# Pairwise-distance layer of the four-layer graph stack: norm product moved from VectorE to GpSimd, clip moved into ScalarE, pipeline one unit deeper

A Trainium2 kernel in raw Bass, reviewed for correctness before it was run.

## The reference

~~~python
import numpy as np
import jax
import jax.numpy as jnp
def _softmax(x, axis=-1):
    return jax.nn.softmax(x, axis=axis)
def _gelu(x):
    return jax.nn.gelu(x, approximate=True)
def _silu(x):
    return jax.nn.silu(x)
def _sigmoid(x):
    return jax.nn.sigmoid(x)
def _layernorm(x, axis=-1, eps=1e-05):
    m = jnp.mean(x, axis=axis, keepdims=True)
    v = jnp.var(x, axis=axis, keepdims=True)
    return (x - m) / jnp.sqrt(v + eps)
def _scatter_add(tgt, idx, src, axis=0):
    return tgt.at[idx].add(src)
def _segment_sum(src, seg, n):
    return jax.ops.segment_sum(src, seg, n)
kernel_name = 'mk_adj_preln_d4_adj_r2_6950bc'
def setup_inputs(seed: int=0):
    np.random.seed(seed)
    _w = jnp.asarray
    def _rec_inputs():
        import jax
        import jax.numpy as jnp
        _gk = jax.random.key(seed)
        x = -0.000929 + 1 * jax.random.normal(jax.random.fold_in(_gk, 1), (3327, 64), jnp.float32)
        _a = jax.random.bernoulli(jax.random.fold_in(_gk, 2), 0.00480914, (3327, 3327))
        _a = jnp.logical_or(_a, jnp.swapaxes(_a, -1, -2))
        _a = jnp.logical_or(_a, jnp.eye(3327, dtype=bool))
        _af = _a.astype(jnp.float32)
        adj = _af
        return (x, adj)
    x, adj = _rec_inputs()
    def _L0_gnn_setup():
        import jax, jax.numpy as jnp
        import numpy as np
        N, D_IN, D_OUT = (8192, 64, 64)
        AVG_DEG = 32.0
        L2_EPS = 1e-12
        key = jax.random.key(seed)
        kx, ka, kw, kb = jax.random.split(key, 4)
        X = jax.random.normal(kx, (N, D_IN), dtype=jnp.float32)
        adj = (jax.random.uniform(ka, (N, N)) < AVG_DEG / N).astype(jnp.float32)
        bound = 1.0 / np.sqrt(2 * D_IN)
        W = jax.random.uniform(kw, (2 * D_IN, D_OUT), dtype=jnp.float32, minval=-bound, maxval=bound)
        b = jax.random.uniform(kb, (D_OUT,), dtype=jnp.float32, minval=-bound, maxval=bound)
        return {'X': X, 'adj': adj, 'W': W, 'b': b}
    _L0_gnn_all = _L0_gnn_setup()
    _L0_gnn_in = {k: v for k, v in _L0_gnn_all.items() if k in ('W', 'b')}
    del _L0_gnn_all
    def _L1_gnn_setup():
        import jax, jax.numpy as jnp
        import numpy as np
        N, D, H = (8192, 64, 128)
        GAIN = 0.2
        key = jax.random.key(seed)
        ks = jax.random.split(key, 6)
        X = jax.random.normal(ks[0], (N, D), dtype=jnp.float32)
        t = jax.random.uniform(ks[1], (1,), dtype=jnp.float32)
        Wt = jax.random.uniform(ks[2], (N, N), dtype=jnp.float32)
        B = GAIN * jnp.eye(D, dtype=jnp.float32) + 0.01 * jax.random.normal(ks[3], (D, D), dtype=jnp.float32)
        W1 = jax.random.normal(ks[4], (D + 1, H), dtype=jnp.float32) * (1.0 / np.sqrt(D + 1))
        b1 = jnp.zeros((H,), dtype=jnp.float32)
        W2 = jax.random.normal(ks[5], (H, D), dtype=jnp.float32) * (1.0 / np.sqrt(H))
        b2 = jnp.zeros((D,), dtype=jnp.float32)
        return {'X': X, 't': t, 'Wt': Wt, 'B': B, 'W1': W1, 'b1': b1, 'W2': W2, 'b2': b2}
    _L1_gnn_all = _L1_gnn_setup()
    _L1_gnn_in = {k: v for k, v in _L1_gnn_all.items() if k in ('t', 'B', 'W1', 'b1', 'W2', 'b2')}
    del _L1_gnn_all
    def _L2_gnn_setup():
        import jax, jax.numpy as jnp
        import numpy as np
        CURV = 1.0
        MIN_NORM = 1e-15
        TANH_CLIP = 1.0 - 1e-05
        def _mobius_add(x, y, c):
            x2 = jnp.sum(x * x, axis=-1, keepdims=True)
            y2 = jnp.sum(y * y, axis=-1, keepdims=True)
            xy = jnp.sum(x * y, axis=-1, keepdims=True)
            num = (1.0 + 2.0 * c * xy + c * y2) * x + (1.0 - c * x2) * y
            den = 1.0 + 2.0 * c * xy + c ** 2 * x2 * y2
            return num / jnp.maximum(den, MIN_NORM)
        def _logmap(x, y, c):
            sub = _mobius_add(-x, y, c)
            sub_norm = jnp.maximum(jnp.linalg.norm(sub, axis=-1, keepdims=True), MIN_NORM)
            x2 = jnp.sum(x * x, axis=-1, keepdims=True)
            lam_x = 2.0 / jnp.maximum(1.0 - c * x2, MIN_NORM)
            sqrt_c = jnp.sqrt(c)
            arg = jnp.clip(sqrt_c * sub_norm, 0.0, TANH_CLIP)
            return 2.0 / (sqrt_c * lam_x) * jnp.arctanh(arg) * sub / sub_norm
        def _expmap(x, v, c):
            v_norm = jnp.maximum(jnp.linalg.norm(v, axis=-1, keepdims=True), MIN_NORM)
            x2 = jnp.sum(x * x, axis=-1, keepdims=True)
            lam_x = 2.0 / jnp.maximum(1.0 - c * x2, MIN_NORM)
            sqrt_c = jnp.sqrt(c)
            second = jnp.tanh(sqrt_c * lam_x * v_norm / 2.0) * v / (sqrt_c * v_norm)
            return _mobius_add(x, second, c)
        key = jax.random.key(seed)
        k1, k2, k3 = jax.random.split(key, 3)
        N, C_IN, C_OUT = (768, 64, 64)
        x = jax.random.normal(k1, (N, C_IN), dtype=jnp.float32) * 0.03
        adj = (jax.random.uniform(k2, (N, N)) < 0.02).astype(jnp.float32)
        bound = 1.0 / np.sqrt(C_IN)
        weight = jax.random.uniform(k3, (C_IN, C_OUT), dtype=jnp.float32, minval=-bound, maxval=bound)
        bias = jnp.zeros((C_OUT,), dtype=jnp.float32)
        return {'x': x, 'adj': adj, 'weight': weight, 'bias': bias}
    _L2_gnn_all = _L2_gnn_setup()
    _L2_gnn_in = {k: v for k, v in _L2_gnn_all.items() if k in ('weight', 'bias')}
    del _L2_gnn_all
    def _L3_gnn_setup():
        import jax, jax.numpy as jnp
        import numpy as np
        N, D_IN, D_OUT = (4096, 64, 64)
        MAX_NEIGH = 100
        DECAY = 0.5
        key = jax.random.key(seed)
        k1, k2, k3, k4 = jax.random.split(key, 4)
        stdv = 1.0 / np.sqrt(D_OUT)
        inputs = {'input': jax.random.normal(k1, (N, D_IN), dtype=jnp.float32), 'adj': jax.random.randint(k2, (N, N), 0, 2).astype(jnp.float32), 'weight': jax.random.uniform(k3, (D_IN, D_OUT), minval=-stdv, maxval=stdv, dtype=jnp.float32), 'bias': jax.random.uniform(k4, (D_OUT,), minval=-stdv, maxval=stdv, dtype=jnp.float32)}
        return inputs
    _L3_gnn_all = _L3_gnn_setup()
    _L3_gnn_in = {k: v for k, v in _L3_gnn_all.items() if k in ('weight', 'bias')}
    del _L3_gnn_all
    return {'x': x, 'adj': adj, 'L0_gnn_W': _L0_gnn_in['W'], 'L0_gnn_b': _L0_gnn_in['b'], 'L1_gnn_t': _L1_gnn_in['t'], 'L1_gnn_B': _L1_gnn_in['B'], 'L1_gnn_W1': _L1_gnn_in['W1'], 'L1_gnn_b1': _L1_gnn_in['b1'], 'L1_gnn_W2': _L1_gnn_in['W2'], 'L1_gnn_b2': _L1_gnn_in['b2'], 'L2_gnn_weight': _L2_gnn_in['weight'], 'L2_gnn_bias': _L2_gnn_in['bias'], 'L3_gnn_weight': _L3_gnn_in['weight'], 'L3_gnn_bias': _L3_gnn_in['bias']}
def reference(x, adj, L0_gnn_W, L0_gnn_b, L1_gnn_t, L1_gnn_B, L1_gnn_W1, L1_gnn_b1, L1_gnn_W2, L1_gnn_b2, L2_gnn_weight, L2_gnn_bias, L3_gnn_weight, L3_gnn_bias):
    import jax
    import jax.numpy as jnp
    def _L0_gnn_ref(X, adj, W, b):
        import jax, jax.numpy as jnp
        import numpy as np
        N, D_IN, D_OUT = (8192, 64, 64)
        AVG_DEG = 32.0
        L2_EPS = 1e-12
        deg = jnp.clip(jnp.sum(adj, axis=1, keepdims=True) + 1.0, 1.0, None)
        h_neigh = (adj @ X + X) / deg
        concat = jnp.concatenate([X, h_neigh], axis=1)
        z = concat @ W + b
        out = jax.nn.relu(z)
        norm = jnp.linalg.norm(out, axis=1, keepdims=True)
        return out / jnp.maximum(norm, L2_EPS)
    def _L1_gnn_ref(X, t, Wt, B, W1, b1, W2, b2):
        import jax, jax.numpy as jnp
        import numpy as np
        N, D, H = (8192, 64, 128)
        GAIN = 0.2
        n = X.shape[0]
        tcol = jnp.broadcast_to(t.reshape(1, 1), (n, 1))
        h = jnp.tanh(jnp.concatenate([X, tcol], axis=1) @ W1 + b1)
        u_intra = h @ W2 + b2
        XB = X @ B.T
        u_comm = Wt @ XB - jnp.sum(Wt, axis=1, keepdims=True) * XB
        return u_intra + u_comm
    def _L2_gnn_ref(x, adj, weight, bias):
        import jax, jax.numpy as jnp
        import numpy as np
        CURV = 1.0
        MIN_NORM = 1e-15
        TANH_CLIP = 1.0 - 1e-05
        def _mobius_add(x, y, c):
            x2 = jnp.sum(x * x, axis=-1, keepdims=True)
            y2 = jnp.sum(y * y, axis=-1, keepdims=True)
            xy = jnp.sum(x * y, axis=-1, keepdims=True)
            num = (1.0 + 2.0 * c * xy + c * y2) * x + (1.0 - c * x2) * y
            den = 1.0 + 2.0 * c * xy + c ** 2 * x2 * y2
            return num / jnp.maximum(den, MIN_NORM)
        def _logmap(x, y, c):
            sub = _mobius_add(-x, y, c)
            sub_norm = jnp.maximum(jnp.linalg.norm(sub, axis=-1, keepdims=True), MIN_NORM)
            x2 = jnp.sum(x * x, axis=-1, keepdims=True)
            lam_x = 2.0 / jnp.maximum(1.0 - c * x2, MIN_NORM)
            sqrt_c = jnp.sqrt(c)
            arg = jnp.clip(sqrt_c * sub_norm, 0.0, TANH_CLIP)
            return 2.0 / (sqrt_c * lam_x) * jnp.arctanh(arg) * sub / sub_norm
        def _expmap(x, v, c):
            v_norm = jnp.maximum(jnp.linalg.norm(v, axis=-1, keepdims=True), MIN_NORM)
            x2 = jnp.sum(x * x, axis=-1, keepdims=True)
            lam_x = 2.0 / jnp.maximum(1.0 - c * x2, MIN_NORM)
            sqrt_c = jnp.sqrt(c)
            second = jnp.tanh(sqrt_c * lam_x * v_norm / 2.0) * v / (sqrt_c * v_norm)
            return _mobius_add(x, second, c)
        c = CURV
        deg = jnp.maximum(adj.sum(axis=1, keepdims=True), 1e-08)
        w = adj / deg
        log_ij = _logmap(x[:, None, :], x[None, :, :], c)
        agg = jnp.einsum('ij,ijc->ic', w, log_ij)
        transformed = agg @ weight + bias
        origin = jnp.zeros_like(transformed)
        return _expmap(origin, transformed, c)
    def _L3_gnn_ref(input, adj, weight, bias):
        import jax, jax.numpy as jnp
        import numpy as np
        N, D_IN, D_OUT = (4096, 64, 64)
        MAX_NEIGH = 100
        DECAY = 0.5
        support = input @ weight
        mask = (adj != 0).astype(support.dtype)
        rank = jnp.cumsum(mask, axis=1)
        deg = rank[:, -1:]
        k = jnp.minimum(deg, float(MAX_NEIGH))
        pos = rank - (deg - k)
        w = mask * jnp.where(pos > 0, DECAY ** (k - pos), 0.0)
        out = w @ support + bias
        return out
    h = jnp.maximum(_layernorm(x, axis=-1), 0.0)
    x = x + _L0_gnn_ref(h, adj, L0_gnn_W, L0_gnn_b)
    h = jnp.maximum(_layernorm(x, axis=-1), 0.0)
    x = x + _L1_gnn_ref(h, L1_gnn_t, adj, L1_gnn_B, L1_gnn_W1, L1_gnn_b1, L1_gnn_W2, L1_gnn_b2)
    h = jnp.maximum(_layernorm(x, axis=-1), 0.0)
    x = x + _L2_gnn_ref(h, adj, L2_gnn_weight, L2_gnn_bias)
    h = jnp.maximum(_layernorm(x, axis=-1), 0.0)
    x = x + _L3_gnn_ref(h, adj, L3_gnn_weight, L3_gnn_bias)
    return x
_drawn_inputs = setup_inputs
def setup_inputs(seed=0):
    import zlib
    import numpy as np
    out = dict(_drawn_inputs(seed))
    spreads = {'L1_gnn_b1': (0.0, 0.315), 'L1_gnn_b2': (0.0, 0.1), 'L2_gnn_bias': (0.0, 0.329)}
    factors = {}
    for name, (base, spread) in spreads.items():
        noise = np.random.default_rng([zlib.crc32(name.encode()), seed]).standard_normal(out[name].shape)
        drawn = base * np.exp(spread * noise) if base else spread * noise
        out[name] = jnp.asarray(drawn.astype(out[name].dtype))
    for name, factor in factors.items():
        out[name] = (out[name] * factor).astype(out[name].dtype)
    return out
~~~

## The kernel before

This version passed the check below.

Parts that the change does not touch are left out, as marked.

~~~python
import concourse.bass as bass
from concourse import mybir
from contextlib import ExitStack
N = 3327
D = 64
HID = 128
P = 128
NB = 26
NP = NB * P
NC = NB // 2
CW = 2 * P
K2 = D + 2
NW = D + 1
SPL = 3 * D
EXB = 38
UB = (8, 6)
UO = (0, 8)
UT = (2, 8)
HORIZON = 100
EDGE = 16384.0
MIN_NORM = 1e-15
LN_FLOOR = 2.0 ** -63
TANH_CLIP = 1.0 - 1e-05
EPS = 1e-05
L2_EPS = 1e-12
NORM_FLOOR = 2.0 ** -22
def gnn_stack(nc, x, adj_cols, adj_mask, w_self, w_neigh, b0, t1, bt1, w11, b11, w12, b12,
              w_hyp, b_hyp, w_dec, b_dec, out):
    fp32, bf16, i16 = mybir.dt.float32, mybir.dt.bfloat16, mybir.dt.int16
    ALU, ACT = mybir.AluOpType, mybir.ActivationFunctionType
    AX = mybir.AxisListType.X
    ctx = ExitStack()
    with ctx:
        cursor = [(nc.sbuf_base + 63) // 64 * 64]
        def place(name, shape, dt=fp32):
            n = 1
            for s in shape[1:]:
                n *= s
# ... lines 39 to 41 left out
        def sem(name):
            return ctx.enter_context(nc.semaphore(name))
# ... lines 44 to 47 left out
        base = place("base", [P, NB, D])
        small = place("small", [P, 16, 2])
        ones_row = place("ones_row", [1, P])
        rows = place("rows", [P, 2, SPL])
# ... lines 52 to 86 left out
        row_pair = place("row_pair", [P, 2, 2, D])
        lhs_one = place("lhs_one", [K2, 2, P])
        featT = place("featT", [D, 2, CW])
        x2 = place("x2", [P, NB])
        x_b = place("x_b", [P, NB])
        pn = place("pn", [P, 8, NB])
        late = cursor[0]
        assert late <= nc.sbuf_base + 63 + 40000
        xrow = place("xrow", [P, EXB, NW])
        lhs_aug = place("lhs_aug", [K2, NP])
        rhs_aug = place("rhs_aug", [K2, EXB * P])
        x_b_row = place("x_b_row", [P, EXB * P])
        UW = [n * P for n in UB]
        mask = [[place(f"mask{u}{k}", [P, UW[u] + 6 * P]) for k in range(2)] for u in range(2)]
        den = place("den", [P, UW[0]])
        dist = [place(f"dist{u}", [P, UW[u]]) for u in range(2)]
        inv = [place(f"inv{u}", [P, UW[u]]) for u in range(2)]
        nrm = [place(f"nrm{u}", [P, UW[u]]) for u in range(2)]
        gain = [place(f"gain{u}", [P, UW[u]]) for u in range(2)]
        p_dir = [place(f"p_dir{u}", [P, UW[u]]) for u in range(2)]
        p_tr = [place(f"p_tr{u}", [P, 6 * P]) for u in range(2)]
        behind3 = cursor[0]
        s_spl = place("s_spl", [P, NB, SPL], bf16)
        countsT = place("countsT", [NB, NP], bf16)
        later = place("later", [NB, NB, P], bf16)
        adj4 = [place("adj4_0", [P, NB * CW], bf16)]
        assert cursor[0] <= nc.sbuf_usable_end, cursor
        cursor[0] = late
        adj4.append(place("adj4_1", [P, NB * CW], bf16))
        w_exp = [place(f"w_exp{k}", [P, NB, CW], i16) for k in range(2)]
        o_buf = place("o_buf", [P, 2, 2, D])
        post = [place(f"post{k}", [P, NB, D]) for k in range(4)]
        assert cursor[0] <= behind3
        lo = ctx.enter_context(nc.psum_tensor("lo", [P, 2048], fp32))
        hi = ctx.enter_context(nc.psum_tensor("hi", [P, 2048], fp32))
# ... lines 122 to 171 left out
        dist_ready = sem("dist_ready")
        apart = sem("apart")
        prod_ready = sem("prod_ready")
        inv_ready = sem("inv_ready")
        nrm_ready = sem("nrm_ready")
        logs_ready = sem("logs_ready")
        atanh_ready = sem("atanh_ready")
        gain_ready = sem("gain_ready")
        dir_ready = sem("dir_ready")
        turn_ready = sem("turn_ready")
        tr_ready = sem("tr_ready")
        dir_used = sem("dir_used")
        tr_used = sem("tr_used")
# ... lines 185 to 200 left out
        class Chain:
            def __init__(self, eng, s):
                self.eng, self.s, self.n, self.base = eng, s, 0, 0
            def __call__(self, ins):
                ins.then_inc(self.s, 1)
                self.n += 1
                self.eng.wait_ge(self.s, self.base + self.n)
            def turn(self, start, index, steps):
                self.base, self.n = start + index * steps, 0
        def each_pair(eng, body):
            body(0, 0)
            body(1, 1)
            with eng.Fori(2, NC - 1, 2) as c:
                body(c, 0)
                body(c + 1, 1)
            body(NC - 1, 0)
        UNITS = 4 * NC
        GROUP = [(j, min(4, NB - j)) for j in range(0, NB, 4)]
        GROUPS = ((len(GROUP) + 1) // 2, len(GROUP) // 2)
        W_SHIFT = 128.0 * HORIZON - EDGE
        def each_unit(eng, body):
            for t in range(4):
                body(t, t % 2)
            with eng.Fori(1, NC) as s:
                for t in range(4):
                    body(4 * s + t, t % 2)
        def wide(v, n=D):
            return v.unsqueeze(2).broadcast_to([P, v.shape[1], n])
        def pair(t, c):
            return t[:, bass.ds(2 * c, 2)]
        @block.sync
        def _(sp):
            sp.dma_start(x_all[:, :, :], x).then_inc(x_all_loaded, 16)
            for dst, src in ((w0, (w_self, w_neigh, b0)),):
                sp.dma_start(dst[0:D, 0:D], src[0]).then_inc(weights_loaded, 16)
                sp.dma_start(dst[0:D, D:2 * D], src[1]).then_inc(weights_loaded, 16)
                sp.dma_start(dst[D:NW, 0:D], src[2]).then_inc(weights_loaded, 16)
            sp.dma_start(w1b[:, :], bt1).then_inc(weights_loaded, 16)
            sp.dma_start(w1h[:, :], w11[0:D, :]).then_inc(weights_loaded, 16)
            sp.dma_start(t_rows[0:1], w11[D:NW, :]).then_inc(weights_loaded, 16)
            sp.dma_start(t_rows[1:2], b11).then_inc(weights_loaded, 16)
# ... lines 242 to 259 left out
            def load_mask(i, r, u, s):
                if not isinstance(s, int) or s >= 1:
                    sp.wait_ge(tr_ready, 2 * (4 * s + 2 * r + u) - 6)
                at = u * (UW[0] + 6 * P)
                sp.dma_start(mask[u][r][:, :], adj_mask[i, :, at:at + UW[u] + 6 * P]) \
                    .then_inc(mask_loaded[u][r], 16)
            for r in range(2):
# ... lines 267 to 279 left out
        def _(pool):
# ... lines 281 to 305 left out
            pool.wait_ge(z_split, NC)
            next_adj(NC - 2, 1)
            next_adj(NC - 1, 0)
            pool.wait_ge(h2_ready, NC)
            step(pool.memset(pick_b[:, :], 0.0))
            step(pool.affine_select(out=pick_b[:, :], in_=pick_b[:, :], compare_op=ALU.not_equal, fill=1.0,
                                    base=-D, pattern=[[0, P]], channel_multiplier=1))
            pool.affine_select(out=pick_b[:, :], in_=pick_b[:, :], compare_op=ALU.not_equal, fill=-1.0,
                               base=-D - 1, pattern=[[0, P]], channel_multiplier=1).then_inc(late_made, 1)
            step(pool.memset(ident16[:, :], 0.0))
            pool.affine_select(out=ident16[:, :], in_=ident16[:, :], compare_op=ALU.not_equal, fill=1.0,
                               base=0, pattern=[[-1, P]], channel_multiplier=1).then_inc(late_made, 1)
            step(pool.memset(later[:, :, :], 0.0))
            pool.affine_select(out=later[:, :, :], in_=later[:, :, :], compare_op=ALU.is_ge, fill=-128.0,
                               base=0, pattern=[[1, NB], [0, P]], channel_multiplier=-1).then_inc(late_made, 1)
            def product(t, u):
                pool.wait_ge(apart, t + 1)
                if not isinstance(t, int) or t >= 2:
                    pool.wait_ge(gain_ready, t - 1)
                pool.tensor_tensor(inv[u][:, :], den[:, 0:UW[u]], dist[u][:, :], ALU.mult).then_inc(prod_ready, 1)
            def twice_atanh(t, u):
                pool.wait_ge(logs_ready, t + 1)
                pool.tensor_tensor(gain[u][:, :], gain[u][:, :], nrm[u][:, :], ALU.subtract) \
                    .then_inc(atanh_ready, 1)
            def unit(t, u):
                product(t, u)
                if not isinstance(t, int) or t >= 1:
                    twice_atanh(t - 1, 1 - u)
            def load_adj4(c, q):
                pool.dma_start(adj4[q][:, :], adj_cols[c]).then_inc(adj4_loaded[q], 16)
            load_adj4(0, 0)
            each_unit(pool, unit)
            twice_atanh(UNITS - 1, 1)
            pool.wait_ge(tr_used, UNITS)
            load_adj4(1, 1)
            def next_adj4(c, q):
                pool.wait_ge(exps_made[0], GROUPS[0] * (c - 1))
                pool.wait_ge(exps_made[1], GROUPS[1] * (c - 1))
                load_adj4(c, q)
            with pool.Fori(2, NC - 1, 2) as c:
                next_adj4(c, 0)
                next_adj4(c + 1, 1)
            next_adj4(NC - 1, 0)
        @block.scalar
        def _(act):
            step = Chain(act, act_step)
            def root(n, dst, src):
                act.wait_ge(var_ready, n + 1)
# ... lines 354 to 367 left out
            def layer12(c, q):
                root(2 * c + 1, small[:, 4, :], small[:, 3, :])
                root(2 * c + 2, small[:, 9, :], small[:, 8, :])
                copy_hT(NC + c)
                act.wait_ge(hid_ready, c + 1)
                act.activation(hidT[:, :], mm[:, 0:CW], ACT.Tanh, bias=bias11[:, :]).then_inc(tanh_ready, 1)
            with act.Fori(0, NC) as c:
                layer12(c, 0)
            with act.Fori(0, NC) as c:
                root(2 * NC + 1 + c, small[:, 9, :], small[:, 8, :])
            def settled():
                act.wait_ge(consts_made, 2)
# ... lines 380 to 383 left out
                act.activation(rhs_aug[:, bass.ds(c * CW, CW)], aug_ps[q][0:K2, CW:2 * CW], ACT.Copy) \
                    .then_inc(aug_copied, 1)
                act.wait_ge(row_ready, c + 1)
                settled()
                act.activation(x_b_row[:, bass.ds(c * CW, CW)], row_ps[q][:, 0:CW], ACT.Copy) \
                    .then_inc(row_copied, 1)
            act.wait_ge(h2_ready, NC)
            each_pair(act, augment)
            act.preload_act_table_set("natural_log_exp_and_others")
            def block_weights(s, r):
                if not isinstance(s, int) or s >= 1:
                    act.wait_ge(dist_ready, 4 * s + 2 * r - 2)
                settled()
                act.activation(lhs_one[:, r, :], lhs_aug[:, bass.ds((2 * s + r) * P, P)], ACT.Copy) \
                    .then_inc(lhs_copied, 1)
            def inverse(t, u):
                act.wait_ge(prod_ready, t + 1)
                step(act.activation(inv[u][:, :], inv[u][:, :], ACT.Ln, bias=LN_FLOOR))
                act.activation(inv[u][:, :], inv[u][:, :], ACT.Exp, scale=-0.5).then_inc(inv_ready, 1)
            def logs(t, u):
                act.wait_ge(nrm_ready, t + 1)
                act.activation(gain[u][:, :], nrm[u][:, :], ACT.Ln, bias=1.0)
                act.activation(nrm[u][:, :], nrm[u][:, :], ACT.Ln, scale=-1.0, bias=1.0).then_inc(logs_ready, 1)
            def units(s):
                for r in range(2):
                    for u in range(2):
                        t = 4 * s + 2 * r + u
                        step.turn(act3, t, 1)
                        inverse(t, u)
                        if u == 0 and (r == 0 or not isinstance(s, int) or s < NC - 1):
                            block_weights(s + r, 1 - r)
                        if not isinstance(t, int) or t >= 1:
                            logs(t - 1, 1 - u)
            act3 = step.n
            block_weights(0, 0)
            units(0)
            with act.Fori(1, NC - 1) as s:
                units(s)
            units(NC - 1)
            logs(UNITS - 1, 1)
            def copy_feat(c, q, n):
                act.wait_ge(pair_turned, n + c + 1)
                act.activation(featT[:, q, :], (tp, ux_bank)[q][0:D, 0:CW], ACT.Copy).then_inc(feat_ready, 1)
            each_pair(act, lambda c, q: copy_feat(c, q, 0))
            root(3 * NC + 1, pn[:, 6, :], pn[:, 5, :])
            act.wait_ge(nv_ready, 1)
            act.activation(pn[:, 7, :], pn[:, 6, :], ACT.Tanh).then_inc(tanh3_ready, 1)
            root(3 * NC + 2, pn[:, 2, :], pn[:, 1, :])
            for k in range(0, NB, 4):
                n = min(4, NB - k) * P
                act.wait_ge(counts_turned, k // 4 + 1)
                act.activation(countsT[:, k * P:k * P + n], agg[0:NB, k // 4 % 2, 0:n], ACT.Copy) \
                    .then_inc(counts_copied, 1)
            each_pair(act, lambda c, q: copy_feat(c, q, NC))
            def weights(c, q):
                for g, (j, n) in enumerate(GROUP):
                    if g % 2 == 0:
                        act.wait_ge(exps_made[0], GROUPS[0] * c + g // 2 + 1)
                        if g == 0 and (not isinstance(c, int) or c >= 2):
                            act.wait_ge(agg_ready, 2 * NC + c - 1)
                        act.activation(w_exp[q][:, j:j + n, :].rearrange("p j n -> p (j n)"),
                                       exp_ps[0][:, 0:n * CW], ACT.Relu, bias=W_SHIFT) \
                            .then_inc(exps_read[0], 1)
            each_pair(act, weights)
        @block.tensor
        def _(pe):
# ... lines 450 to 532 left out
            for b in range(4):
                pe.matmul(agg[:, b, :], ones_row[:, :], zero_row[:, :], start=True, stop=False,
                          skip_group_check=True)
            def distances(s, r, u):
                t = 4 * s + 2 * r + u
                if u == 0:
                    pe.wait_ge(lhs_copied, 2 * s + r + 1)
                if not isinstance(t, int) or t >= 1:
                    pe.wait_ge(apart, t)
                for at in range(0, UW[u], 512):
                    n = min(512, UW[u] - at)
                    ins = pe.matmul(dist_ps[:, at:at + n], lhs_one[:, r, :],
                                    rhs_aug[:, bass.ds(s * CW + UO[u] * P + at, n)], start=True, stop=True)
                ins.then_inc(dist_ready, 1)
            def sums(s, r, u):
                t = 4 * s + 2 * r + u
                pe.wait_ge(gain_ready, t + 1)
                for h in range(2):
                    if not isinstance(t, int) or t >= 1:
                        pe.wait_ge(tr_ready, 2 * t - 1 + h)
                    for k in range(3):
                        at = (UT[u] - UO[u] + 3 * h + k) * P
                        ins = pe.transpose(turn_ps[:, h, k * P:(k + 1) * P], gain[u][:, at:at + P], ident[:, :])
                    ins.then_inc(turn_ready, 1)
                pe.wait_ge(dir_ready, t + 1)
                for k in range(UB[u]):
                    j = (2 * s + UO[u] + k) % NB
                    ins = pe.matmul(lo[:, bass.ds(acc_at(j), NW)], p_dir[u][:, k * P:(k + 1) * P],
                                    xrow[:, 2 * s + r, :], start=False, stop=False, skip_group_check=True)
                ins.then_inc(dir_used, 1)
                for h in range(2):
                    pe.wait_ge(tr_ready, 2 * t + 1 + h)
                    for k in range(3):
                        m = 3 * h + k
                        ins = pe.matmul(lo[:, bass.ds(acc_at(2 * s + r), NW)], p_tr[u][:, m * P:(m + 1) * P],
                                        xrow[:, 2 * s + UT[u] + m, :], start=False, stop=False,
                                        skip_group_check=True)
                ins.then_inc(tr_used, 1)
            def units(s):
                for r in range(2):
                    for u in range(2):
                        last = isinstance(s, int) and s == NC - 1 and r == 1 and u == 1
                        if not last:
                            k = 2 * r + u + 1
                            distances(s + k // 4, k // 2 % 2, k % 2)
                        if r == 1:
                            sums(s, 0, u)
                        elif not isinstance(s, int) or s >= 1:
                            sums(s - 1, 1, u)
            distances(0, 0, 0)
            units(0)
            with pe.Fori(1, NC - 1) as s:
                units(s)
            units(NC - 1)
            sums(NC - 1, 1, 0)
            sums(NC - 1, 1, 1)
            pe.wait_ge(late_loaded, 64)
            def linear(c, q, n, w, bias):
                pe.wait_ge(pair_ready, n + c + 1)
                pe.matmul((tp, ux_bank)[q][0:D, 0:P], row_pair[:, q, 0, :], ident[:, :], start=True, stop=True)
                pe.matmul((tp, ux_bank)[q][0:D, P:CW], row_pair[:, q, 1, :], ident[:, :], start=True, stop=True) \
                    .then_inc(pair_turned, 1)
                pe.wait_ge(feat_ready, n + c + 1)
                if n or not isinstance(c, int) or c >= 2:
                    pe.wait_ge(lin_read, n + c - 1)
                for b in range(2):
                    dst = (mm, one)[q][:, b * P:b * P + D]
                    ins = pe.matmul(dst, featT[:, q, b * P:(b + 1) * P], w[:, :], start=True, stop=bias is None)
                    if bias is not None:
                        ins = pe.matmul(dst, ones_row[:, :], bias[:, :], start=False, stop=True)
                ins.then_inc(lin_ready, 1)
            each_pair(pe, lambda c, q: linear(c, q, 0, w2h, b2h))
            for k in range(0, NB, 4):
                if k >= 8:
                    pe.wait_ge(counts_copied, k // 4 - 1)
                for m in range(min(4, NB - k)):
                    ins = pe.matmul(agg[0:NB, k // 4 % 2, m * P:(m + 1) * P], counts[:, k + m, :],
                                    ident16[:, :], start=True, stop=True)
                ins.then_inc(counts_turned, 1)
            each_pair(pe, lambda c, q: linear(c, q, NC, w3d, None))
            pe.wait_ge(lin_read, 2 * NC)
            pe.wait_ge(counts_copied, (NB + 3) // 4)
# ... lines 615 to 646 left out
        def _(dve):
            step = Chain(dve, dve_step)
            s = [small[:, k, :] for k in range(16)]
            def root(n):
                dve.wait_ge(root_ready, n + 1)
# ... lines 652 to 655 left out
            step(dve.tensor_reduce(sa[0], x_all[:, :, :], AX, ALU.add))
            step(dve.tensor_scalar(sa[0], sa[0], -1.0 / D, None, ALU.mult))
            step(dve.tensor_tensor(x_all[:, :, :], x_all[:, :, :], wide(sa[0]), ALU.add))
            step(dve.tensor_tensor(sq_all[:, :, :], x_all[:, :, :], x_all[:, :, :], ALU.mult))
# ... lines 660 to 663 left out
            def norm0(c, q):
                if not isinstance(c, int) or c >= 2:
                    dve.wait_ge(turned, c - 1)
                dve.scalar_tensor_tensor(h_pair[:, q], pair(x_all, c), 0.0, wide(sa[3][:, bass.ds(2 * c, 2)]),
                                         ALU.max, ALU.mult).then_inc(h_ready, 1)
            def split(chain, dst, v, n, last=None):
                chain(dve.tensor_copy(dst[:, :, 0:D], v))
                chain(dve.tensor_tensor(t_b[:, :, :], v, dst[:, :, 0:D], ALU.subtract))
                chain(dve.tensor_copy(dst[:, :, D:2 * D], t_b[:, :, :]))
                ins = dve.tensor_tensor(dst[:, :, 2 * D:SPL], t_b[:, :, :], dst[:, :, D:2 * D], ALU.subtract)
                chain(ins) if last is None else ins.then_inc(last, 1)
            def split0(c, q):
                step.turn(start, c, 4)
                dve.wait_ge(z_ready, c + 1)
                m = (mm, one)[q][:, 0:CW].rearrange("p (b n) -> p b n", b=2)
# ... lines 679 to 692 left out
            def layer_norm(v, h, n, event):
# ... lines 694 to 700 left out
                step(dve.reciprocal(s[10], s[9]))
                dve.scalar_tensor_tensor(h, t_b[:, :, :], 0.0, wide(s[10]), ALU.max, ALU.mult) \
                    .then_inc(event, 1)
            def sum_parts(v):
                return v.rearrange("p b (k d) -> p b d k", k=3)
            def layer12(c, q):
                step.turn(start1, c, STEPS1)
                dve.wait_ge(agg_ready, c + 1)
                got = agg[:, 2 * q:2 * q + 2, :]
# ... lines 710 to 713 left out
                step(dve.tensor_reduce(t_a[:, :, :], sum_parts(rows[:, :, :]), AX, ALU.add))
                step(dve.tensor_scalar(deg[:, bass.ds(2 * c, 2)], s[0], 0.0, None, ALU.add))
                step(dve.tensor_scalar(s[1], s[0], 1.0, 1.0, ALU.add, ALU.max))
                step(dve.reciprocal(s[2], s[1]))
                step(dve.tensor_tensor(t_a[:, :, :], t_a[:, :, :], wide(s[2]), ALU.mult))
                step(dve.tensor_tensor(t_a[:, :, :], t_a[:, :, :], pair(base, c), ALU.add))
                step(dve.scalar_tensor_tensor(t_b[:, :, :], t_a[:, :, :], 0.0, t_a[:, :, :], ALU.max, ALU.mult))
                dve.tensor_reduce(s[3], t_b[:, :, :], AX, ALU.add).then_inc(var_ready, 1)
                root(2 * c + 1)
                step(dve.tensor_scalar(s[5], s[4], L2_EPS, None, ALU.max))
                step(dve.reciprocal(s[6], s[5]))
                step(dve.scalar_tensor_tensor(t_b[:, :, :], t_a[:, :, :], 0.0, wide(s[6]), ALU.max, ALU.mult))
                dve.wait_ge(x_in_sem[q], (c // 2 + 1) * 16)
                step(dve.tensor_tensor(t_a[:, :, :], t_b[:, :, :], x_in[:, q], ALU.add))
# ... lines 728 to 737 left out
            def layer2(c, q):
                step.turn(start2, c, STEPS2)
                dve.wait_ge(agg_ready, NC + c + 1)
                dve.tensor_reduce(t_a[:, :, :], sum_parts(agg[:, 2 * q:2 * q + 2, 0:SPL]), AX, ALU.add) \
                    .then_inc(agg_read, 1)
                dve.wait_ge(agg_read, NC + c + 1)
                step(dve.tensor_tensor(t_a[:, :, :], t_a[:, :, :], pair(base, c), ALU.add))
                dve.tensor_scalar(pair(base, c), t_a[:, :, :], 0.0, None, ALU.add).then_inc(x2_ready, 1)
                layer_norm(t_a[:, :, :], pair(h2, c), 2 * NC + 1 + c, h2_ready)
                assert step.n == STEPS2, step.n
# ... lines 748 to 753 left out
            start3 = start2 + STEPS2 * NC
            step.turn(start3, 0, 0)
            dve.wait_ge(h2_ready, NC)
            sq = post[1][:, :, :]
# ... lines 758 to 763 left out
            def augment(c, q):
                step.turn(start3 + 7, c, 3)
                if not isinstance(c, int) or c >= 2:
                    dve.wait_ge(aug_turned, c - 1)
                norms = x2[:, bass.ds(2 * c, 2)].unsqueeze(2)
                step(dve.tensor_scalar(aug_l[:, q, :, 0:D], pair(h2, c), 1.0, None, ALU.mult))
                step(dve.tensor_scalar(aug_r[:, q, :, 0:D], pair(h2, c), -2.0, None, ALU.mult))
                step(dve.tensor_scalar(aug_l[:, q, :, D:D + 1], norms, 1.0, None, ALU.mult))
                dve.tensor_scalar(aug_r[:, q, :, D + 1:K2], norms, 1.0, None, ALU.mult).then_inc(aug_made, 1)
            each_pair(dve, augment)
            start3 += 7 + 3 * NC
            step.turn(start3, 0, 0)
            step(dve.tensor_scalar(x_b[:, :], x2[:, :], -1.0, 1.0, ALU.mult, ALU.add))
            step(dve.tensor_copy(xrow[:, 0:NB, 0:D], h2[:, :, :]))
            step(dve.tensor_scalar(xrow[:, 0:NB, D:NW], x2[:, :].unsqueeze(2), 1.0, None, ALU.add))
            dve.tensor_copy(xrow[:, NB:EXB, :], xrow[:, 0:EXB - NB, :]).then_inc(wrapped, 1)
            dve.wait_ge(row_copied, NC)
            dve.tensor_copy(rhs_aug[:, NP:EXB * P], rhs_aug[:, 0:EXB * P - NP]).then_inc(wrapped, 1)
            dve.tensor_copy(x_b_row[:, NP:EXB * P], x_b_row[:, 0:EXB * P - NP]).then_inc(wrapped, 1)
            dve.wait_ge(wrapped, 3)
            def front(s, r, u):
                t = 4 * s + 2 * r + u
                if not isinstance(t, int) or t >= 1:
                    dve.wait_ge(prod_ready, t)
                dve.wait_ge(dist_ready, t + 1)
                d, w = den[:, 0:UW[u]], dist_ps[:, 0:UW[u]]
                step(dve.scalar_tensor_tensor(d, x_b_row[:, bass.ds(s * CW + UO[u] * P, UW[u])],
                                              x_b[:, bass.ds(2 * s + r, 1)], w, ALU.mult, ALU.add))
                step(dve.tensor_scalar(d, d, MIN_NORM, None, ALU.max))
                dve.scalar_tensor_tensor(dist[u][:, :], d, NORM_FLOOR, w, ALU.mult, ALU.max).then_inc(apart, 1)
            def middle(t, u):
                dve.wait_ge(inv_ready, t + 1)
                step(dve.tensor_tensor(nrm[u][:, :], dist[u][:, :], inv[u][:, :], ALU.mult))
                dve.tensor_scalar(nrm[u][:, :], nrm[u][:, :], TANH_CLIP, None, ALU.min).then_inc(nrm_ready, 1)
            def back(s, r, u):
                t = 4 * s + 2 * r + u
                dve.wait_ge(atanh_ready, t + 1)
                dve.scalar_tensor_tensor(gain[u][:, :], gain[u][:, :], 0.5, inv[u][:, :], ALU.mult, ALU.mult) \
                    .then_inc(gain_ready, 1)
                dve.wait_ge(gain_ready, t + 1)
                dve.wait_ge(mask_loaded[u][r], 16 * s + 16)
                if not isinstance(t, int) or t >= 2:
                    dve.wait_ge(dir_used, t - 1)
                dve.tensor_tensor(p_dir[u][:, :], gain[u][:, :], mask[u][r][:, 0:UW[u]], ALU.mult) \
                    .then_inc(dir_ready, 1)
                if not isinstance(t, int) or t >= 2:
                    dve.wait_ge(tr_used, t - 1)
                for h in range(2):
                    dve.wait_ge(turn_ready, 2 * t + h + 1)
                    dve.tensor_tensor(p_tr[u][:, 3 * h * P:3 * (h + 1) * P], turn_ps[:, h, 0:3 * P],
                                      mask[u][r][:, UW[u] + 3 * h * P:UW[u] + 3 * (h + 1) * P], ALU.mult) \
                        .then_inc(tr_ready, 1)
            def units(s):
                for r in range(2):
                    for u in range(2):
                        k = 2 * r + u
                        step.turn(start3, 4 * s + k, 3)
                        front(s, r, u)
                        if k >= 1 or not isinstance(s, int) or s >= 1:
                            middle(4 * s + k - 1, 1 - u)
                        else:
                            step.eng.wait_ge(apart, 1)
                            step(dve.tensor_copy(s16, s16b))
                        if k >= 2:
                            back(s, 0, u)
                        elif not isinstance(s, int) or s >= 1:
                            back(s - 1, 1, u)
            start3 += step.n
            s16, s16b = small[:, 14, :], small[:, 15, :]
            step.turn(start3, 0, 0)
            step(dve.memset(s16b, 0.0))
            start3 += 1
            units(0)
            with dve.Fori(1, NC) as s:
                units(s)
            start3 += 3 * UNITS
            step.turn(start3, 0, 0)
            middle(UNITS - 1, 1)
            back(NC - 1, 1, 0)
            back(NC - 1, 1, 1)
            dve.wait_ge(tr_used, UNITS)
            u_sum, tmp, lin = post[0], post[1], post[2]
            p = [pn[:, k, :] for k in range(8)]
            for b in range(4):
                n = min(7, NB - 7 * b)
                got = agg[:, b, 0:504].rearrange("p (k n) -> p k n", k=7)[:, 0:n]
                step(dve.tensor_copy(u_sum[:, 7 * b:7 * b + n, :], got[:, :, 0:D]))
                step(dve.tensor_copy(pn[:, 0, 7 * b:7 * b + n].unsqueeze(2), got[:, :, D:NW]))
            step(dve.tensor_tensor(tmp[:, :, :], u_sum[:, :, :], h2[:, :, :], ALU.mult))
            step(dve.tensor_reduce(p[1], tmp[:, :, :], AX, ALU.add))
            step(dve.scalar_tensor_tensor(p[2], p[1], -2.0, p[0], ALU.mult, ALU.add))
            step(dve.tensor_tensor(tmp[:, :, :], h2[:, :, :], wide(p[2]), ALU.mult))
            step(dve.tensor_tensor(u_sum[:, :, :], u_sum[:, :, :], wide(x_b[:, :]), ALU.mult))
            step(dve.tensor_tensor(u_sum[:, :, :], u_sum[:, :, :], tmp[:, :, :], ALU.subtract))
            step(dve.tensor_scalar(p[3], deg[:, :], 1e-8, None, ALU.max))
            step(dve.reciprocal(p[4], p[3]))
            step(dve.tensor_scalar(p[3], x_b[:, :], MIN_NORM, None, ALU.max))
            step(dve.tensor_tensor(p[3], p[3], p[4], ALU.mult))
            def rows_out(c, q, n, v, scale, op0):
                if n or not isinstance(c, int) or c >= 2:
                    dve.wait_ge(pair_turned, n + c - 1)
                dve.scalar_tensor_tensor(row_pair[:, q], pair(v, c), 0.0 if op0 == ALU.max else 1.0,
                                         wide(scale[:, bass.ds(2 * c, 2)]), op0, ALU.mult).then_inc(pair_ready, 1)
            def take(c, q):
                dve.wait_ge(lin_ready, c + 1)
                got = (mm, one)[q][:, 0:CW].rearrange("p (b n) -> p b n", b=2)[:, :, 0:D]
                dve.tensor_scalar(pair(lin, c), got, 1.0, None, ALU.mult).then_inc(lin_read, 1)
            def ahead(out_of, into):
                out_of(0, 0)
# ... lines 873 to 886 left out
            root(3 * NC + 1)
            dve.tensor_scalar(p[6], p[6], MIN_NORM, None, ALU.max).then_inc(nv_ready, 1)
            dve.wait_ge(nv_ready, 1)
            step(dve.reciprocal(p[5], p[6]))
# ... lines 891 to 896 left out
            step(dve.tensor_reduce(p[0], base[:, :, :], AX, ALU.add))
            step(dve.tensor_scalar(p[0], p[0], -1.0 / D, None, ALU.mult))
            step(dve.tensor_tensor(hc[:, :, :], base[:, :, :], wide(p[0]), ALU.add))
            step(dve.tensor_tensor(sq4[:, :, :], hc[:, :, :], hc[:, :, :], ALU.mult))
# ... lines 901 to 907 left out
            def split4(c, q):
                step.turn(start4, c, 3)
                dve.wait_ge(lin_ready, NC + c + 1)
                got = (mm, one)[q][:, 0:CW].rearrange("p (b n) -> p b n", b=2)[:, :, 0:D]
                split(step, pair(s_spl, c), got, c, lin_read)
            ahead(lambda c, q: rows_out(c, q, NC, hc, p[3], ALU.max), split4)
            start4 += 3 * NC
            def layer4(c, q):
                for g, (j, n) in enumerate(GROUP):
                    if g % 2 == 1:
                        dve.wait_ge(exps_made[1], GROUPS[1] * c + g // 2 + 1)
                        if g == 1 and (not isinstance(c, int) or c >= 2):
                            dve.wait_ge(agg_ready, 2 * NC + c - 1)
                        dve.tensor_scalar(w_exp[q][:, j:j + n, :].rearrange("p j n -> p (j n)"),
                                          exp_ps[1][:, 0:n * CW], W_SHIFT, 0.0, ALU.add, ALU.max) \
                            .then_inc(exps_read[1], 1)
            def result(c, q):
                step.turn(start4, c, 1)
                dve.wait_ge(agg_ready, 2 * NC + c + 1)
                dve.tensor_reduce(t_a[:, :, :], sum_parts(agg[:, 2 * q:2 * q + 2, 0:SPL]), AX, ALU.add) \
                    .then_inc(agg_read, 1)
                dve.wait_ge(agg_read, 2 * NC + c + 1)
                if not isinstance(c, int) or c >= 2:
                    dve.wait_ge(out_sent[q], c // 2 * 16)
                step(dve.tensor_scalar(t_a[:, :, :], t_a[:, :, :], 2.0 ** (127 - HORIZON), None, ALU.mult))
                dve.tensor_tensor(o_buf[:, q], t_a[:, :, :], pair(base, c), ALU.add).then_inc(out_made, 1)
                dve.wait_ge(out_made, c + 1)
# ... lines 935 to 942 left out
def kernel(x, adj, L0_gnn_W, L0_gnn_b, L1_gnn_t, L1_gnn_B, L1_gnn_W1, L1_gnn_b1, L1_gnn_W2, L1_gnn_b2,
# ... lines 944 to 976 left out
    for name, a in laid.items():
        arrays[f"in_{name}"] = np.ascontiguousarray(a)
        args.append(nc.dram_tensor(f"in_{name}", a.shape, mybir.dt.from_np(a.dtype), kind="ExternalInput").ap())
    args.append(nc.dram_tensor("out_rows", (P, NB, D), mybir.dt.float32, kind="ExternalOutput").ap())
# ... lines 981 to 984 left out
~~~

## The change

The hyperbolic layer's 52 units run as a software pipeline over five engines, and VectorE carries much of each unit. The change moves `dist * inv` to GpSimd and folds the `TANH_CLIP` clamp into a ScalarE Relu with exactly representable constants. It also lets `back` and `sums` trail `front` by three units instead of two. `inv` gets four slots for the longer lifetime, and new waits protect `dist` and `gain`, which keep two.

~~~diff
--- before.py
+++ after.py
@@ -19,9 +19,9 @@
 HORIZON = 100
 EDGE = 16384.0
 MIN_NORM = 1e-15
 LN_FLOOR = 2.0 ** -63
-TANH_CLIP = 1.0 - 1e-05
+TANH_CLIP = 1.0 - 168 * 2.0 ** -24
 EPS = 1e-05
 L2_EPS = 1e-12
 NORM_FLOOR = 2.0 ** -22
 def gnn_stack(nc, x, adj_cols, adj_mask, w_self, w_neigh, b0, t1, bt1, w11, b11, w12, b12,
@@ -98,10 +98,10 @@
         x_b_row = place("x_b_row", [P, EXB * P])
         UW = [n * P for n in UB]
         mask = [[place(f"mask{u}{k}", [P, UW[u] + 6 * P]) for k in range(2)] for u in range(2)]
         den = place("den", [P, UW[0]])
-        dist = [place(f"dist{u}", [P, UW[u]]) for u in range(2)]
-        inv = [place(f"inv{u}", [P, UW[u]]) for u in range(2)]
+        dist = [place(f"dist{k}", [P, UW[k]]) for k in range(2)]
+        inv = [place(f"inv{k}", [P, UW[k % 2]]) for k in range(4)]
         nrm = [place(f"nrm{u}", [P, UW[u]]) for u in range(2)]
         gain = [place(f"gain{u}", [P, UW[u]]) for u in range(2)]
         p_dir = [place(f"p_dir{u}", [P, UW[u]]) for u in range(2)]
         p_tr = [place(f"p_tr{u}", [P, 6 * P]) for u in range(2)]
@@ -218,13 +218,13 @@
         GROUP = [(j, min(4, NB - j)) for j in range(0, NB, 4)]
         GROUPS = ((len(GROUP) + 1) // 2, len(GROUP) // 2)
         W_SHIFT = 128.0 * HORIZON - EDGE
         def each_unit(eng, body):
-            for t in range(4):
-                body(t, t % 2)
+            for k in range(4):
+                body(k, k)
             with eng.Fori(1, NC) as s:
-                for t in range(4):
-                    body(4 * s + t, t % 2)
+                for k in range(4):
+                    body(4 * s + k, k)
         def wide(v, n=D):
             return v.unsqueeze(2).broadcast_to([P, v.shape[1], n])
         def pair(t, c):
             return t[:, bass.ds(2 * c, 2)]
@@ -317,26 +317,35 @@
                                base=0, pattern=[[-1, P]], channel_multiplier=1).then_inc(late_made, 1)
             step(pool.memset(later[:, :, :], 0.0))
             pool.affine_select(out=later[:, :, :], in_=later[:, :, :], compare_op=ALU.is_ge, fill=-128.0,
                                base=0, pattern=[[1, NB], [0, P]], channel_multiplier=-1).then_inc(late_made, 1)
-            def product(t, u):
+            def product(t, k):
                 pool.wait_ge(apart, t + 1)
-                if not isinstance(t, int) or t >= 2:
-                    pool.wait_ge(gain_ready, t - 1)
-                pool.tensor_tensor(inv[u][:, :], den[:, 0:UW[u]], dist[u][:, :], ALU.mult).then_inc(prod_ready, 1)
-            def twice_atanh(t, u):
+                if not isinstance(t, int) or t >= 4:
+                    pool.wait_ge(gain_ready, t - 3)
+                pool.tensor_tensor(inv[k][:, :], den[:, 0:UW[k % 2]], dist[k % 2][:, :], ALU.mult) \
+                    .then_inc(prod_ready, 1)
+            def norm(t, k):
+                pool.wait_ge(inv_ready, t + 1)
+                pool.tensor_tensor(nrm[k % 2][:, :], dist[k % 2][:, :], inv[k][:, :], ALU.mult).then_inc(nrm_ready, 1)
+            def twice_atanh(t, k):
+                u = k % 2
                 pool.wait_ge(logs_ready, t + 1)
                 pool.tensor_tensor(gain[u][:, :], gain[u][:, :], nrm[u][:, :], ALU.subtract) \
                     .then_inc(atanh_ready, 1)
-            def unit(t, u):
-                product(t, u)
+            def unit(t, k):
+                product(t, k)
                 if not isinstance(t, int) or t >= 1:
-                    twice_atanh(t - 1, 1 - u)
+                    norm(t - 1, (k - 1) % 4)
+                if not isinstance(t, int) or t >= 2:
+                    twice_atanh(t - 2, (k - 2) % 4)
             def load_adj4(c, q):
                 pool.dma_start(adj4[q][:, :], adj_cols[c]).then_inc(adj4_loaded[q], 16)
             load_adj4(0, 0)
             each_unit(pool, unit)
-            twice_atanh(UNITS - 1, 1)
+            norm(UNITS - 1, 3)
+            twice_atanh(UNITS - 2, 2)
+            twice_atanh(UNITS - 1, 3)
             pool.wait_ge(tr_used, UNITS)
             load_adj4(1, 1)
             def next_adj4(c, q):
                 pool.wait_ge(exps_made[0], GROUPS[0] * (c - 1))
@@ -395,33 +404,43 @@
                     act.wait_ge(dist_ready, 4 * s + 2 * r - 2)
                 settled()
                 act.activation(lhs_one[:, r, :], lhs_aug[:, bass.ds((2 * s + r) * P, P)], ACT.Copy) \
                     .then_inc(lhs_copied, 1)
-            def inverse(t, u):
+            def inverse(t, k):
                 act.wait_ge(prod_ready, t + 1)
-                step(act.activation(inv[u][:, :], inv[u][:, :], ACT.Ln, bias=LN_FLOOR))
-                act.activation(inv[u][:, :], inv[u][:, :], ACT.Exp, scale=-0.5).then_inc(inv_ready, 1)
-            def logs(t, u):
+                step(act.activation(inv[k][:, :], inv[k][:, :], ACT.Ln, bias=LN_FLOOR))
+                act.activation(inv[k][:, :], inv[k][:, :], ACT.Exp, scale=-0.5).then_inc(inv_ready, 1)
+            def logs(t, k):
+                u = k % 2
                 act.wait_ge(nrm_ready, t + 1)
-                act.activation(gain[u][:, :], nrm[u][:, :], ACT.Ln, bias=1.0)
-                act.activation(nrm[u][:, :], nrm[u][:, :], ACT.Ln, scale=-1.0, bias=1.0).then_inc(logs_ready, 1)
+                step(act.activation(nrm[u][:, :], nrm[u][:, :], ACT.Relu, scale=-1.0, bias=TANH_CLIP))
+                if not isinstance(t, int) or t >= 2:
+                    act.wait_ge(tr_ready, 2 * t - 2)
+                    act.wait_ge(dir_ready, t - 1)
+                act.activation(gain[u][:, :], nrm[u][:, :], ACT.Ln, scale=-1.0, bias=1.0 + TANH_CLIP)
+                act.activation(nrm[u][:, :], nrm[u][:, :], ACT.Ln, bias=1.0 - TANH_CLIP).then_inc(logs_ready, 1)
             def units(s):
                 for r in range(2):
                     for u in range(2):
-                        t = 4 * s + 2 * r + u
-                        step.turn(act3, t, 1)
-                        inverse(t, u)
+                        k = 2 * r + u
+                        t = 4 * s + k
+                        step.turn(act3, t, 2)
+                        if isinstance(t, int) and t == 0:
+                            step.n = 1
+                        inverse(t, k)
                         if u == 0 and (r == 0 or not isinstance(s, int) or s < NC - 1):
                             block_weights(s + r, 1 - r)
                         if not isinstance(t, int) or t >= 1:
-                            logs(t - 1, 1 - u)
-            act3 = step.n
+                            logs(t - 1, (k - 1) % 4)
+            act3 = step.n - 1
             block_weights(0, 0)
             units(0)
             with act.Fori(1, NC - 1) as s:
                 units(s)
             units(NC - 1)
-            logs(UNITS - 1, 1)
+            step.turn(act3, UNITS, 2)
+            step.n = 0
+            logs(UNITS - 1, 3)
             def copy_feat(c, q, n):
                 act.wait_ge(pair_turned, n + c + 1)
                 act.activation(featT[:, q, :], (tp, ux_bank)[q][0:D, 0:CW], ACT.Copy).then_inc(feat_ready, 1)
             each_pair(act, lambda c, q: copy_feat(c, q, 0))
@@ -571,20 +590,21 @@
             def units(s):
                 for r in range(2):
                     for u in range(2):
                         last = isinstance(s, int) and s == NC - 1 and r == 1 and u == 1
+                        k = 2 * r + u
                         if not last:
-                            k = 2 * r + u + 1
-                            distances(s + k // 4, k // 2 % 2, k % 2)
-                        if r == 1:
-                            sums(s, 0, u)
+                            distances(s + (k + 1) // 4, (k + 1) // 2 % 2, (k + 1) % 2)
+                        if k == 3:
+                            sums(s, 0, 0)
                         elif not isinstance(s, int) or s >= 1:
-                            sums(s - 1, 1, u)
+                            sums(s - 1, (k + 1) // 2, (k + 1) % 2)
             distances(0, 0, 0)
             units(0)
             with pe.Fori(1, NC - 1) as s:
                 units(s)
             units(NC - 1)
+            sums(NC - 1, 0, 1)
             sums(NC - 1, 1, 0)
             sums(NC - 1, 1, 1)
             pe.wait_ge(late_loaded, 64)
             def linear(c, q, n, w, bias):
@@ -789,17 +809,16 @@
                 d, w = den[:, 0:UW[u]], dist_ps[:, 0:UW[u]]
                 step(dve.scalar_tensor_tensor(d, x_b_row[:, bass.ds(s * CW + UO[u] * P, UW[u])],
                                               x_b[:, bass.ds(2 * s + r, 1)], w, ALU.mult, ALU.add))
                 step(dve.tensor_scalar(d, d, MIN_NORM, None, ALU.max))
-                dve.scalar_tensor_tensor(dist[u][:, :], d, NORM_FLOOR, w, ALU.mult, ALU.max).then_inc(apart, 1)
-            def middle(t, u):
-                dve.wait_ge(inv_ready, t + 1)
-                step(dve.tensor_tensor(nrm[u][:, :], dist[u][:, :], inv[u][:, :], ALU.mult))
-                dve.tensor_scalar(nrm[u][:, :], nrm[u][:, :], TANH_CLIP, None, ALU.min).then_inc(nrm_ready, 1)
+                if not isinstance(t, int) or t >= 2:
+                    dve.wait_ge(nrm_ready, t - 1)
+                dve.scalar_tensor_tensor(dist[u][:, :], d, NORM_FLOOR, w, ALU.mult, ALU.max) \
+                    .then_inc(apart, 1)
             def back(s, r, u):
                 t = 4 * s + 2 * r + u
                 dve.wait_ge(atanh_ready, t + 1)
-                dve.scalar_tensor_tensor(gain[u][:, :], gain[u][:, :], 0.5, inv[u][:, :], ALU.mult, ALU.mult) \
+                dve.scalar_tensor_tensor(gain[u][:, :], gain[u][:, :], 0.5, inv[2 * r + u][:, :], ALU.mult, ALU.mult) \
                     .then_inc(gain_ready, 1)
                 dve.wait_ge(gain_ready, t + 1)
                 dve.wait_ge(mask_loaded[u][r], 16 * s + 16)
                 if not isinstance(t, int) or t >= 2:
@@ -813,33 +832,22 @@
                     dve.tensor_tensor(p_tr[u][:, 3 * h * P:3 * (h + 1) * P], turn_ps[:, h, 0:3 * P],
                                       mask[u][r][:, UW[u] + 3 * h * P:UW[u] + 3 * (h + 1) * P], ALU.mult) \
                         .then_inc(tr_ready, 1)
             def units(s):
-                for r in range(2):
-                    for u in range(2):
-                        k = 2 * r + u
-                        step.turn(start3, 4 * s + k, 3)
-                        front(s, r, u)
-                        if k >= 1 or not isinstance(s, int) or s >= 1:
-                            middle(4 * s + k - 1, 1 - u)
-                        else:
-                            step.eng.wait_ge(apart, 1)
-                            step(dve.tensor_copy(s16, s16b))
-                        if k >= 2:
-                            back(s, 0, u)
-                        elif not isinstance(s, int) or s >= 1:
-                            back(s - 1, 1, u)
+                for k in range(4):
+                    step.turn(start3, 4 * s + k, 2)
+                    front(s, k // 2, k % 2)
+                    if k == 3:
+                        back(s, 0, 0)
+                    elif not isinstance(s, int) or s >= 1:
+                        back(s - 1, (k + 1) // 2, (k + 1) % 2)
             start3 += step.n
-            s16, s16b = small[:, 14, :], small[:, 15, :]
-            step.turn(start3, 0, 0)
-            step(dve.memset(s16b, 0.0))
-            start3 += 1
             units(0)
             with dve.Fori(1, NC) as s:
                 units(s)
-            start3 += 3 * UNITS
+            start3 += 2 * UNITS
             step.turn(start3, 0, 0)
-            middle(UNITS - 1, 1)
+            back(NC - 1, 0, 1)
             back(NC - 1, 1, 0)
             back(NC - 1, 1, 1)
             dve.wait_ge(tr_used, UNITS)
             u_sum, tmp, lin = post[0], post[1], post[2]
~~~

## The check

The check is the build for the chip, then a run in the instruction-level simulator with its race detector on. The run must end, and the outputs must be finite and agree with the reference within bounds. The ways it can end:

A. it passes
B. a data race: two accesses to the same memory (SBUF, PSUM or DRAM) that nothing orders, a PSUM bank conflict among them
C. a semaphore race: a wait that different increments can meet, or an increment or clear that is not ordered with a wait and can change what the wait sees
D. deadlock or hang: instructions wait on each other for ever, whether the build finds the cycle, the simulator stops, or the run times out
E. NaN or inf turns up in an output or on the way
F. wrong values: finite, but they differ from the reference by more than the check allows
G. a read of memory that was never written or still holds another tile's data, or an access out of bounds
H. the build refuses the kernel: no space, an operand or instruction that the hardware rules do not allow, or a check of the builder such as low-precision accumulation
I. the chip stops the program with an error

## The review, before the run

Order per unit t is now as follows.
- GpSimd: `product(t)`, `norm(t-1)`, `twice_atanh(t-2)`.
- ScalarE: `inverse(t)`, `logs(t-1)`.
- VectorE: `front(t)`, `back(t-3)`.
- TensorE: `distances(t+1)`, `sums(t-3)`.

The index forms `(k + 1) // 2, (k + 1) % 2` with `s - 1` give units 4s-3, 4s-2 and 4s-1 for k = 0, 1, 2. k = 3 gives 4s. All 52 units are covered once the tails run.

**Buffers**
- `den`: `front(t)` waits `prod_ready` >= t, so `product(t-1)` has read it. Safe.
- `dist[u]`: `front(t)` waits `nrm_ready, t - 1`, so `norm(t-2)` is done. `product(t-2)` is covered by `prod_ready`. Two slots suffice.
- `inv[k]`: `product(t)` waits `gain_ready, t - 3`, so `back(t-4)` has read its slot. `norm(t-4)` precedes that through the logs and atanh chain. Slot sizes follow `k % 2`. Safe.
- `gain[u]`: `logs(t)` waits `tr_ready, 2 * t - 2` and `dir_ready, t - 1`. Both mean `back(t-2)` has finished with `gain`. The `tr_ready` wait also covers the TensorE transposes, through `turn_ready`. Safe.
- `nrm[u]`: ScalarE's last write is ordered by `logs_ready`. `twice_atanh(t-2)` reads the slot that `norm(t)` overwrites, and only GpSimd program order separates them. Both touch the same partitions, so the same Q7 cores, and this is write-after-read. The old `logs` relied on the same kind of order on ScalarE between its two `Ln` calls, and that version passed.
- `p_dir`, `p_tr`, `mask` and `turn_ps` keep their old waits, which are written in unit numbers and remain correct. `dist_ps` is still guarded by `apart`, and no engine gains a new PSUM access.

**Step counters**
- ScalarE: let n0 be the count before the loop, so `act3` = n0-1. Unit 0 sets `step.n = 1`, makes one step and waits n0+1.
- Unit t >= 1 starts at n0-1+2t and makes two steps. Before the final `logs` the semaphore holds n0+103, which equals n0-1+104.
- VectorE: two steps per `front`, `turn(..., 2)`, and `2 * UNITS` afterwards. The dummy copy and its memset are gone together.

**Deadlock**
- `front(t)` needs `norm(t-2)`, in GpSimd unit t-1, which needs `inverse(t-2)`. The `logs(t-4)` ahead of that needs `back(t-6)`, in VectorE unit t-3.
- `back(t-3)` needs `twice_atanh(t-3)`, in GpSimd unit t-1. That needs `logs(t-3)`, which needs `back(t-5)`. Every edge points to earlier work.
- Tail: `logs(50)` needs `back(48)`, in VectorE unit 51. `logs(51)` needs `back(49)`, which needs `twice_atanh(49)`, in GpSimd unit 51. No cycle.

**Numerics**
- 1e-5 * 2^24 is 167.8, so 168 * 2^-24 gives the same fp32 clip as before.
- `1.0 + TANH_CLIP` and `1.0 - TANH_CLIP` are exact in fp32. After the Relu the log arguments lie in [1, 2) and [1e-5, 1], so no NaN.
- An overlarge norm becomes 0 and clips correctly. Small norms lose about 1e-7 absolute, much as before.
- Relu belongs to every table set, as the Trainium skill's ScalarE page says of cheap functions.

**Space**
- `inv` grows by 4096 + 3072 = 7168 bytes per partition. From `late` to the end of `adj4_0` is now about 178.6 KB.
- Against roughly 208 KiB usable (the Trainium skill, SBUF page), `late` must start below about 34.4 KB if the base is near zero. The visible assert only bounds it at 40,000.
- The placements that decide this are left out, so `assert cursor[0] <= nc.sbuf_usable_end` deserves the least trust. Keeping `dist` at two slots, with a wait in place of more buffers, suggests the budget was considered.
- The late overlays (`adj4_1`, `w_exp`, `o_buf`, `post`) end about 67.6 KB after `late`, before `dist` and `inv`, so their aliasing does not move.

Float biases are already used with `Ln` and `Relu` (`LN_FLOOR`, `W_SHIFT`), so the new ones should be accepted.

A 74%, B 8%, C 2%, D 3%, E 1%, F 2%, G 1%, H 8%, I 1%.

Forecast: A

## The result

The version failed with a data race.

~~~text
RaceCondition: Single-core race (core 0)
WRITE(nrm0_109) without proper synchronization with prior op READ(nrm0_109) which is Pool instruction #41, but this WRITE is only synchronized with Pool instructions through #40.
Prior Instruction I-383 :  PL TensorTensor wait:S[logs_ready]>=1 out=[dt.float32@gain0_111_set:[[1024, 128], [1, 1024]]] in=[dt.float32@gain0_111_set:[[1024, 128], [1, 1024]], dt.float32@nrm0_109_set:[[1024, 128], [1, 1024]]] op=AluOpType.subtract  update:S[atanh_ready]++1
Current Instruction I-387 :  PL TensorTensor wait:S[inv_ready]>=3 out=[dt.float32@nrm0_109_set:[[1024, 128], [1, 1024]]] in=[dt.float32@dist0_103_set:[[1024, 128], [1, 1024]], dt.float32@inv2_107_set:[[1024, 128], [1, 1024]]] op=AluOpType.mult  update:S[nrm_ready]++1
~~~

## The repair

A later version passed the same check. Against the failing version:

~~~diff
--- before.py
+++ after.py
@@ -319,18 +319,20 @@
             pool.affine_select(out=later[:, :, :], in_=later[:, :, :], compare_op=ALU.is_ge, fill=-128.0,
                                base=0, pattern=[[1, NB], [0, P]], channel_multiplier=-1).then_inc(late_made, 1)
             def product(t, k):
                 pool.wait_ge(apart, t + 1)
                 if not isinstance(t, int) or t >= 4:
                     pool.wait_ge(gain_ready, t - 3)
                 pool.tensor_tensor(inv[k][:, :], den[:, 0:UW[k % 2]], dist[k % 2][:, :], ALU.mult) \
                     .then_inc(prod_ready, 1)
             def norm(t, k):
+                if not isinstance(t, int) or t >= 2:
+                    pool.wait_ge(atanh_ready, t - 1)
                 pool.wait_ge(inv_ready, t + 1)
                 pool.tensor_tensor(nrm[k % 2][:, :], dist[k % 2][:, :], inv[k][:, :], ALU.mult).then_inc(nrm_ready, 1)
             def twice_atanh(t, k):
                 u = k % 2
                 pool.wait_ge(logs_ready, t + 1)
                 pool.tensor_tensor(gain[u][:, :], gain[u][:, :], nrm[u][:, :], ALU.subtract) \
                     .then_inc(atanh_ready, 1)
             def unit(t, k):
                 product(t, k)
~~~

## Why

The two accesses are both on GpSimd. `twice_atanh(t, k)` reads `nrm[u]` and signals `atanh_ready`. `norm(t, k)` writes `nrm[k % 2]`. `nrm` has two slots, so `norm(t)` overwrites the slot that `twice_atanh(t - 2)` reads.

GpSimd issues the start of the sequence in this order:
- unit 0: `product(0)`
- unit 1: `product(1)`, `norm(0)`
- unit 2: `product(2)`, `norm(1)`, `twice_atanh(0)`
- unit 3: `product(3)`, `norm(2)`, `twice_atanh(1)`

The tool's prior instruction waits `S[logs_ready]>=1`, which is `logs_ready, t + 1` with t = 0, so it is `twice_atanh(0)`. The current one waits `S[inv_ready]>=3`, so it is `norm(2)`. Its operands `dist0` and `inv2` agree with k = 2. Both touch `nrm0`, the first as a read and the second as a write.

The waits GpSimd has passed by then do not cover the read:
- `product(3)` waits `apart` >= 4. `front(3)` raises it after waiting `nrm_ready, t - 1`, which is 2, so `norm(1)` is known to be complete.
- `inv_ready` >= 3 comes from `inverse(2)`, which ScalarE issues before `logs(1)`. It shows `product(2)` complete and, through `logs(0)`, `norm(0)`.
- No wait reaches the completion of `twice_atanh(0)`. The `gain_ready` wait in `product` starts only at t = 4.

This fits the message: synchronised "through #40" when the read is #41. In code order `norm(1)` is the GpSimd compute instruction just before `twice_atanh(0)`.

The gap does not close later. Before `norm(t - 1)`, `product(t)` waits `gain_ready, t - 3`, which shows the `gain` write of `back(t - 4)` and hence `twice_atanh(t - 4)`. The slot needs `twice_atanh(t - 3)`, so the known completion is one unit short on every trip.

The repair adds `pool.wait_ge(atanh_ready, t - 1)` to `norm` for t >= 2. `atanh_ready` at t - 1 means `twice_atanh(t - 2)` has completed, which is exactly the read of the slot about to be written. For t = 2 the wait is for 1, the increment of the instruction the tool named.

This is a real ordering edge, so it cures what the check reports. It cannot deadlock by itself, because `twice_atanh(t - 2)` stands earlier in GpSimd's own stream. In the tail, `norm(51)` waits for 50, raised by `twice_atanh(49)` in unit 51. Units 0 and 1 need no wait, since nothing has yet read their slots through `twice_atanh`. The diff shown contains nothing else, and the rest of the change passes with it.

The former `logs` on ScalarE read `nrm[u]` and then overwrote it with no wait between, and that version passed. The runs show that the detector objected on GpSimd and not there. They do not show the rule by which it tells the two apart.

## On a chip

Probably no harm on a chip: the GPSIMD page of the Trainium skill says core k serves the same 16 partitions of every instruction and starts the next one as soon as it finishes its share of the last, and both instructions here cover the same 128 partitions. The hazard that page measured is a core reading what a different core wrote, which this pair does not do. No hardware run is shown, so this is an inference from the page and the access patterns.

## The review in hindsight

The review found the exact pair and then closed it with the wrong argument: "only GpSimd program order separates them. Both touch the same partitions, so the same Q7 cores, and this is write-after-read." It supported this with "The old `logs` relied on the same kind of order on ScalarE between its two `Ln` calls, and that version passed."

That precedent is for another pair of instructions, the second of which itself read `nrm[u]`. It was assumed, without checking, that the race detector credits GpSimd program order. The argument about Q7 cores speaks of the chip, while the check runs a simulator with a race detector.

The code offered a test before any run. The old GpSimd loop held only `product` and `twice_atanh`, which shared no buffer, so that loop gave no example of a GpSimd reuse left to program order. Tracing `gain_ready, t - 3` back through `back` to `atanh_ready` would have shown the known completion one unit short. In the printed code nothing but VectorE's `back` waited on `atanh_ready`.

With that suspicion open, B at 8% was too low. "Least trust" went to the space assert, which did not fail.

## What to carry to other kernels

When an operation moves onto an engine that already reads the same buffer, a dependency once carried by a cross-engine semaphore may become a same-engine one; look for a wait that covers it. Count, per slot, which completion the waits prove, and compare it with the read being overwritten: here it was one unit short. One pair on one engine that passed the race detector with no wait between is no evidence that program order will pass for another pair.
